# Per-token sums of squares for the q/k norms, recast as wide ones-matmuls, a ScalarE evacuation and a PE transpose

A Trainium2 kernel in raw Bass, reviewed for correctness before it was run.

## The reference

~~~python
import numpy as np
import jax
import jax.numpy as jnp
def _softmax(x, axis=-1):
    return jax.nn.softmax(x, axis=axis)
def _gelu(x):
    return jax.nn.gelu(x, approximate=True)
def _silu(x):
    return jax.nn.silu(x)
def _sigmoid(x):
    return jax.nn.sigmoid(x)
def _layernorm(x, axis=-1, eps=1e-05):
    m = jnp.mean(x, axis=axis, keepdims=True)
    v = jnp.var(x, axis=axis, keepdims=True)
    return (x - m) / jnp.sqrt(v + eps)
def _scatter_add(tgt, idx, src, axis=0):
    return tgt.at[idx].add(src)
def _segment_sum(src, seg, n):
    return jax.ops.segment_sum(src, seg, n)
kernel_name = 'mk_adaln_d2_jaxref_r8_57b593'
def setup_inputs(seed: int=0):
    np.random.seed(seed)
    _w = jnp.asarray
    def _L0_attn_setup():
        import jax, jax.numpy as jnp
        import numpy as np
        B, T, HID = (2, 256, 256)
        NKH, NVH = (16, 32)
        DK, DV = (128, 128)
        R = NVH // NKH
        KDIM, VDIM = (NKH * DK, NVH * DV)
        CONV_K = 4
        EPS = 1e-06
        def _silu(x):
            return x * jax.nn.sigmoid(x)
        def _l2norm(x, eps=1e-06):
            return x * jax.lax.rsqrt(jnp.sum(x * x, axis=-1, keepdims=True) + eps)
        key = jax.random.key(seed)
        ks = jax.random.split(key, 8)
        w = lambda k, shape, sc=0.02: jax.random.normal(k, shape, jnp.float32) * sc
        return {'hidden_states': jax.random.normal(ks[0], (B, T, HID), jnp.float32), 'W_qkvz': w(ks[1], (HID, 2 * KDIM + 2 * VDIM)), 'W_ba': w(ks[2], (HID, 2 * NVH)), 'conv_w': w(ks[3], (2 * KDIM + VDIM, CONV_K), 0.1), 'dt_bias': jnp.ones((NVH,), jnp.float32), 'A_log': jax.random.normal(ks[4], (NVH,), jnp.float32), 'norm_weight': jnp.ones((DV,), jnp.float32), 'W_out': w(ks[5], (VDIM, HID))}
    _L0_attn_in = _L0_attn_setup()
    def _L0_ffn_setup():
        import jax, jax.numpy as jnp
        import numpy as np
        DIM = 256
        HID = 704
        ZERO_POINT = 128.0
        def _qlinear(x, wq, scale):
            W = (wq.astype(jnp.float32) - ZERO_POINT) * scale[:, None]
            return jnp.einsum('bsd,hd->bsh', x, W)
        key = jax.random.key(seed)
        ks = jax.random.split(key, 7)
        B, S = (4, 256)
        sg = jax.random.uniform(ks[1], (HID,)) * (0.02 / np.sqrt(DIM)) + 0.0001
        su = jax.random.uniform(ks[3], (HID,)) * (0.02 / np.sqrt(DIM)) + 0.0001
        sd = jax.random.uniform(ks[5], (DIM,)) * (0.02 / np.sqrt(HID)) + 0.0001
        return {'x': jax.random.normal(ks[0], (B, S, DIM), dtype=jnp.float32), 'wq_gate': jax.random.randint(ks[2], (HID, DIM), 0, 32, dtype=jnp.int32), 's_gate': sg, 'wq_up': jax.random.randint(ks[4], (HID, DIM), 0, 32, dtype=jnp.int32), 's_up': su, 'wq_down': jax.random.randint(ks[6], (DIM, HID), 0, 32, dtype=jnp.int32), 's_down': sd}
    _L0_ffn_in = _L0_ffn_setup()
    _L0_c = _w((lambda *s: np.random.randn(*s).astype(np.float32) * 0.05)(4, 256))
    _L0_wmod = _w((lambda *s: np.random.randn(*s).astype(np.float32) * 0.05)(256, 6 * 256) * 256 ** (-0.5))
    def _L1_attn_setup():
        import jax, jax.numpy as jnp
        import numpy as np
        HIDDEN = 256
        NUM_HEADS = 16
        HEAD_DIM = HIDDEN // NUM_HEADS
        key = jax.random.key(seed)
        ks = jax.random.split(key, 5)
        scale = 1.0 / np.sqrt(HIDDEN)
        x = jax.random.normal(ks[0], (2, 256, HIDDEN), dtype=jnp.float32)
        wq = jax.random.normal(ks[1], (HIDDEN, HIDDEN), dtype=jnp.float32) * scale
        wk = jax.random.normal(ks[2], (HIDDEN, HIDDEN), dtype=jnp.float32) * scale
        wv = jax.random.normal(ks[3], (HIDDEN, HIDDEN), dtype=jnp.float32) * scale
        wo = jax.random.normal(ks[4], (HIDDEN, HIDDEN), dtype=jnp.float32) * scale
        return {'x': x, 'wq': wq, 'wk': wk, 'wv': wv, 'wo': wo}
    _L1_attn_in = _L1_attn_setup()
    def _L1_ffn_setup():
        import math
        import jax, jax.numpy as jnp
        import numpy as np
        DIM = 256
        RANK = 8
        B, T = (4, 512)
        def _orthogonal(key, n):
            a = jax.random.normal(key, (n, n), dtype=jnp.float32)
            q, r = jnp.linalg.qr(a)
            q = q * jnp.sign(jnp.diagonal(r))[None, :]
            return q
        key = jax.random.key(seed)
        kx, kf = jax.random.split(key)
        x = jax.random.normal(kx, (B, T, DIM), dtype=jnp.float32)
        fkeys = jax.random.split(kf, RANK)
        factors = jnp.stack([_orthogonal(fkeys[r], DIM) * (r + 1) ** (-0.5) for r in range(RANK)])
        bias = jnp.zeros((DIM,), dtype=jnp.float32)
        return {'x': x, 'factors': factors, 'bias': bias}
    _L1_ffn_in = _L1_ffn_setup()
    _L1_c = _w((lambda *s: np.random.randn(*s).astype(np.float32) * 0.05)(4, 256))
    _L1_wmod = _w((lambda *s: np.random.randn(*s).astype(np.float32) * 0.05)(256, 6 * 256) * 256 ** (-0.5))
    _d = {'L0_attn_hidden_states': _L0_attn_in['hidden_states'], 'L0_attn_W_qkvz': _L0_attn_in['W_qkvz'], 'L0_attn_W_ba': _L0_attn_in['W_ba'], 'L0_attn_conv_w': _L0_attn_in['conv_w'], 'L0_attn_dt_bias': _L0_attn_in['dt_bias'], 'L0_attn_A_log': _L0_attn_in['A_log'], 'L0_attn_norm_weight': _L0_attn_in['norm_weight'], 'L0_attn_W_out': _L0_attn_in['W_out'], 'L0_ffn_wq_gate': _L0_ffn_in['wq_gate'], 'L0_ffn_s_gate': _L0_ffn_in['s_gate'], 'L0_ffn_wq_up': _L0_ffn_in['wq_up'], 'L0_ffn_s_up': _L0_ffn_in['s_up'], 'L0_ffn_wq_down': _L0_ffn_in['wq_down'], 'L0_ffn_s_down': _L0_ffn_in['s_down'], 'L0_c': _L0_c, 'L0_wmod': _L0_wmod, 'L1_attn_wq': _L1_attn_in['wq'], 'L1_attn_wk': _L1_attn_in['wk'], 'L1_attn_wv': _L1_attn_in['wv'], 'L1_attn_wo': _L1_attn_in['wo'], 'L1_ffn_factors': _L1_ffn_in['factors'], 'L1_ffn_bias': _L1_ffn_in['bias'], 'L1_c': _L1_c, 'L1_wmod': _L1_wmod}
    _x0 = _d['L0_attn_hidden_states']
    _d['L0_attn_hidden_states'] = jax.random.normal(jax.random.fold_in(jax.random.key(seed), 1), (4, 256, 256), dtype=_x0.dtype)
    del _x0
    return _d
def reference(L0_attn_hidden_states, L0_attn_W_qkvz, L0_attn_W_ba, L0_attn_conv_w, L0_attn_dt_bias, L0_attn_A_log, L0_attn_norm_weight, L0_attn_W_out, L0_ffn_wq_gate, L0_ffn_s_gate, L0_ffn_wq_up, L0_ffn_s_up, L0_ffn_wq_down, L0_ffn_s_down, L0_c, L0_wmod, L1_attn_wq, L1_attn_wk, L1_attn_wv, L1_attn_wo, L1_ffn_factors, L1_ffn_bias, L1_c, L1_wmod):
    def _L0_attn_ref(hidden_states, W_qkvz, W_ba, conv_w, dt_bias, A_log, norm_weight, W_out):
        import jax, jax.numpy as jnp
        import numpy as np
        B, T, HID = (2, 256, 256)
        NKH, NVH = (16, 32)
        DK, DV = (128, 128)
        R = NVH // NKH
        KDIM, VDIM = (NKH * DK, NVH * DV)
        CONV_K = 4
        EPS = 1e-06
        def _silu(x):
            return x * jax.nn.sigmoid(x)
        def _l2norm(x, eps=1e-06):
            return x * jax.lax.rsqrt(jnp.sum(x * x, axis=-1, keepdims=True) + eps)
        Bv, Tv = hidden_states.shape[:2]
        qkvz = hidden_states @ W_qkvz
        ba = hidden_states @ W_ba
        qkvz = qkvz.reshape(Bv, Tv, NKH, 2 * DK + 2 * R * DV)
        q, k, v, z = jnp.split(qkvz, [DK, 2 * DK, 2 * DK + R * DV], axis=3)
        v = v.reshape(Bv, Tv, NVH, DV)
        z = z.reshape(Bv, Tv, NVH, DV)
        ba = ba.reshape(Bv, Tv, NKH, 2 * R)
        b, a = jnp.split(ba, 2, axis=3)
        b = b.reshape(Bv, Tv, NVH)
        a = a.reshape(Bv, Tv, NVH)
        mixed = jnp.concatenate([q.reshape(Bv, Tv, KDIM), k.reshape(Bv, Tv, KDIM), v.reshape(Bv, Tv, VDIM)], axis=-1)
        xp = jnp.pad(mixed, ((0, 0), (CONV_K - 1, 0), (0, 0)))
        conv = sum((xp[:, j:j + Tv, :] * conv_w[:, j] for j in range(CONV_K)))
        conv = _silu(conv)
        q, k, v = jnp.split(conv, [KDIM, 2 * KDIM], axis=-1)
        q = q.reshape(Bv, Tv, NKH, DK)
        k = k.reshape(Bv, Tv, NKH, DK)
        v = v.reshape(Bv, Tv, NVH, DV)
        beta = jax.nn.sigmoid(b)
        g = -jnp.exp(A_log) * jax.nn.softplus(a + dt_bias)
        alpha = jnp.exp(g)
        q = jnp.repeat(q, R, axis=2)
        k = jnp.repeat(k, R, axis=2)
        q = _l2norm(q) * DK ** (-0.5)
        k = _l2norm(k)
        def step(S, inp):
            q_t, k_t, v_t, a_t, b_t = inp
            S = S * a_t[..., None, None]
            err = jnp.einsum('bhkv,bhk->bhv', S, k_t)
            v_new = (v_t - err) * b_t[..., None]
            S = S + k_t[..., None] * v_new[..., None, :]
            o = jnp.einsum('bhkv,bhk->bhv', S, q_t)
            return (S, o)
        tm = lambda x: jnp.swapaxes(x, 0, 1)
        S0 = jnp.zeros((Bv, NVH, DK, DV), hidden_states.dtype)
        _, o = jax.lax.scan(step, S0, (tm(q), tm(k), tm(v), tm(alpha), tm(beta)))
        o = jnp.swapaxes(o, 0, 1)
        og = o * _silu(z)
        og = og * jax.lax.rsqrt(jnp.mean(og * og, axis=-1, keepdims=True) + EPS) * norm_weight
        return og.reshape(Bv, Tv, VDIM) @ W_out
    def _L0_ffn_ref(x, wq_gate, s_gate, wq_up, s_up, wq_down, s_down):
        import jax, jax.numpy as jnp
        import numpy as np
        DIM = 256
        HID = 704
        ZERO_POINT = 128.0
        def _qlinear(x, wq, scale):
            W = (wq.astype(jnp.float32) - ZERO_POINT) * scale[:, None]
            return jnp.einsum('bsd,hd->bsh', x, W)
        gate = _qlinear(x, wq_gate, s_gate)
        gate = jax.nn.silu(gate)
        up = _qlinear(x, wq_up, s_up)
        return _qlinear(gate * up, wq_down, s_down)
    def _L1_attn_ref(x, wq, wk, wv, wo):
        import jax, jax.numpy as jnp
        import numpy as np
        HIDDEN = 256
        NUM_HEADS = 16
        HEAD_DIM = HIDDEN // NUM_HEADS
        B, S, _ = x.shape
        q = (x @ wq.T).reshape(B, S, NUM_HEADS, HEAD_DIM)
        k = (x @ wk.T).reshape(B, S, NUM_HEADS, HEAD_DIM)
        v = (x @ wv.T).reshape(B, S, NUM_HEADS, HEAD_DIM)
        scores = jnp.einsum('bqhd,bkhd->bhqk', q, k) / np.sqrt(HEAD_DIM).astype(np.float32)
        causal = jnp.tril(jnp.ones((S, S), dtype=bool))
        scores = jnp.where(causal, scores, -jnp.inf)
        att = jax.nn.softmax(scores, axis=-1)
        out = jnp.einsum('bhqk,bkhd->bqhd', att, v).reshape(B, S, HIDDEN)
        return out @ wo.T
    def _L1_ffn_ref(x, factors, bias):
        import math
        import jax, jax.numpy as jnp
        import numpy as np
        DIM = 256
        RANK = 8
        B, T = (4, 512)
        def _orthogonal(key, n):
            a = jax.random.normal(key, (n, n), dtype=jnp.float32)
            q, r = jnp.linalg.qr(a)
            q = q * jnp.sign(jnp.diagonal(r))[None, :]
            return q
        rank = factors.shape[0]
        mixed = jnp.einsum('btd,rde->bte', x, factors)
        mixed = mixed / math.sqrt(rank) + bias
        return mixed
    x = L0_attn_hidden_states
    mod = (_silu(L0_c) @ L0_wmod).reshape(L0_c.shape[0], 6, 1, -1)
    sa, ca, ga, sb, cb, gb = (mod[:, 0], mod[:, 1], mod[:, 2], mod[:, 3], mod[:, 4], mod[:, 5])
    ga = (2 * (ga >= 0) - 1) * jnp.maximum(jnp.abs(ga), 0.25)
    gb = (2 * (gb >= 0) - 1) * jnp.maximum(jnp.abs(gb), 0.25)
    h = _layernorm(x, axis=-1) * (1 + ca) + sa
    x = x + ga * _L0_attn_ref(h, L0_attn_W_qkvz, L0_attn_W_ba, L0_attn_conv_w, L0_attn_dt_bias, L0_attn_A_log, L0_attn_norm_weight, L0_attn_W_out)
    h = _layernorm(x, axis=-1) * (1 + cb) + sb
    x = x + gb * _L0_ffn_ref(h, L0_ffn_wq_gate, L0_ffn_s_gate, L0_ffn_wq_up, L0_ffn_s_up, L0_ffn_wq_down, L0_ffn_s_down)
    mod = (_silu(L1_c) @ L1_wmod).reshape(L1_c.shape[0], 6, 1, -1)
    sa, ca, ga, sb, cb, gb = (mod[:, 0], mod[:, 1], mod[:, 2], mod[:, 3], mod[:, 4], mod[:, 5])
    ga = (2 * (ga >= 0) - 1) * jnp.maximum(jnp.abs(ga), 0.25)
    gb = (2 * (gb >= 0) - 1) * jnp.maximum(jnp.abs(gb), 0.25)
    h = _layernorm(x, axis=-1) * (1 + ca) + sa
    x = x + ga * _L1_attn_ref(h, L1_attn_wq, L1_attn_wk, L1_attn_wv, L1_attn_wo)
    h = _layernorm(x, axis=-1) * (1 + cb) + sb
    x = x + gb * _L1_ffn_ref(h, L1_ffn_factors, L1_ffn_bias)
    return x
_drawn_inputs = setup_inputs
def setup_inputs(seed=0):
    import zlib
    import numpy as np
    out = dict(_drawn_inputs(seed))
    spreads = {'L0_attn_dt_bias': (1.0, 0.6),
     'L0_attn_norm_weight': (1.0, 0.6),
     'L1_ffn_bias': (0.0, 2.0)}
    factors = {'L0_attn_W_qkvz': 7.321,
     'L0_attn_W_ba': 8.0,
     'L0_attn_conv_w': 7.173,
     'L0_attn_A_log': 8.0,
     'L0_attn_W_out': 7.296,
     'L0_ffn_s_gate': 8.0,
     'L0_ffn_s_up': 26.086,
     'L0_ffn_s_down': 8.0,
     'L0_c': 6.902,
     'L0_wmod': 6.865,
     'L1_attn_wq': 8.0,
     'L1_attn_wk': 8.0,
     'L1_attn_wv': 8.0,
     'L1_attn_wo': 8.0,
     'L1_ffn_factors': 64.0,
     'L1_c': 8.0,
     'L1_wmod': 8.0}
    for name, (base, spread) in spreads.items():
        noise = np.random.default_rng([zlib.crc32(name.encode()), seed]).standard_normal(out[name].shape)
        drawn = base * np.exp(spread * noise) if base else spread * noise
        out[name] = jnp.asarray(drawn.astype(out[name].dtype))
    for name, factor in factors.items():
        out[name] = (out[name] * factor).astype(out[name].dtype)
    return out
~~~

## The kernel before

This version passed the check below.

Parts that the change does not touch are left out, as marked.

~~~python
import concourse.bass as bass
from concourse import mybir
from contextlib import ExitStack
import numpy as np
F32 = mybir.dt.float32
BF16 = mybir.dt.bfloat16
F32R = mybir.dt.float32r
I32 = mybir.dt.int32
ALU = mybir.AluOpType
ACT = mybir.ActivationFunctionType
AX = mybir.AxisListType
B, T, D = 4, 256, 256
P = 128
NC = T // P
NT = B * NC
KC = D // P
NKH, R = 16, 2
NVH = NKH * R
DK = 128
CW = 2 * DK + 2 * R * DK
TAPS = 4
BLK = 32
NBLK = P // BLK
HALF = P // 2
SLOTS = NC * NBLK * B * R
HID = 704
HT = (HID + P - 1) // P
HREM = HID - (HT - 1) * P
NH1, HD = 16, 16
RANK = 8
MODS = 6
def build(nc, x_d, wqkvz_d, wba_d, convw_d, dtb_d, alog_d, nw_d, wout_d, wg_d, sg_d, wu_d, su_d, wd_d, sd_d,
# ... lines 33 to 35 left out
    def sem(name):
        if name not in sems:
            sems[name] = outer.enter_context(nc.semaphore(name))
# ... lines 39 to 50 left out
    with outer:
        def sb(name, shape, dt=F32, ctx=outer):
            return ctx.enter_context(nc.sbuf_tensor(name, shape, dt))
        bank = [outer.enter_context(nc.psum_tensor(f"bank{i}", [P, 512], F32)) for i in range(8)]
        alpha_dr = nc.dram_tensor("alpha_scratch", [NVH, B * T], F32, kind="Internal").ap()
        gates_dr = nc.dram_tensor("gates_scratch", [2 * 2, B, D], F32, kind="Internal").ap()
        blkin_dr = nc.dram_tensor("blk_in_scratch", [NBLK, B, NC, R, BLK, BLK], F32, kind="Internal").ap()
        tinv_dr, ttin_dr = (nc.dram_tensor(name, [NBLK, B, NC, R, BLK, BLK], F32, kind="Internal").ap()
# ... lines 59 to 82 left out
        def ln_pool(pool, i):
            pool.wait_ge(sem("ln_mv"), (i + 1) * NT)
            nc.gpsimd.tensor_scalar(vare[:], mv[:, :, 1], 1e-5, None, ALU.add).then_inc(sem("ln_rstd"), 1)
            pool.wait_ge(sem("ln_rstd"), 2 * i + 1)
            nc.gpsimd.tensor_tensor(rstd[:], vare[:], mhalf[:], ALU.pow).then_inc(sem("ln_rstd"), 1)
# ... lines 88 to 110 left out
        with ExitStack() as s0:
# ... lines 112 to 125 left out
            def _(sp):
                for b in range(B):
                    sp.dma_start(x[:, NC * b:NC * (b + 1), :], x_d[b].rearrange("(c p) d -> p c d", p=P)).then_inc(sem("x_in"), 16)
                for l, (c_d, w_d) in enumerate(((c0_d, wmod0_d), (c1_d, wmod1_d))):
                    for k in range(KC):
                        sp.dma_start(cin[:, l, k, :], c_d[:, k * P:(k + 1) * P].rearrange("b p -> p b"), allow_slow_non_contiguous=True).then_inc(sem("c_in"), 16)
                    sp.dma_start(wmod[l][:], w_d.rearrange("(k p) n -> p k n", p=P)).then_inc(sem(f"wmod_in{l}"), 16)
                    if l == 0:
# ... lines 134 to 150 left out
            def _(act):
# ... lines 152 to 163 left out
                nc.scalar.activation(beta[:].rearrange("p t (h r) -> p (t h) r", r=R), ba(0), ACT.Sigmoid).then_inc(sem("beta"), 1)
                nc.scalar.activation(hh[:], hT[:], ACT.Copy).then_inc(sem("hh"), 1)
            @block.vector
            def _(dve):
# ... lines 168 to 177 left out
                for m in (1, 4):
                    v = modT[:, :, m * KC:(m + 1) * KC, :].rearrange("p l k b -> p l (k b)")
                    nc.vector.tensor_scalar(v, v, 1.0, None, ALU.add).then_inc(sem("modT"), 1)
                ln_vector(dve, 0, lambda t: dve.wait_ge(sem("x_in"), 16 * B))
                gc = Chain(dve, "g_chain")
# ... lines 183 to 187 left out
                dve.wait_ge(sem("g_act"), 1)
                nc.vector.tensor_scalar(gw[:], gu[:], 1.0, None, ALU.add).then_inc(sem("gw"), 1)
                dve.wait_ge(sem("gw"), 1)
                gc.after(nc.vector.tensor_scalar(gd[:], gw[:], -1.0, 1e-30, ALU.add, ALU.add))
# ... lines 192 to 203 left out
                ch.after(nc.vector.tensor_scalar(gsign[:], src, 0.0, 2.0, ALU.is_ge, ALU.mult))
                nc.vector.scalar_tensor_tensor(gsign[:], gsign[:], -1.0, gabs[:], ALU.add, ALU.mult).then_inc(sem("gates"), 1)
                dve.wait_ge(sem("hh"), 1)
                nc.vector.tensor_tensor(hl[:], hT[:], hh[:].bitcast(F32), ALU.subtract).then_inc(sem("hl"), 1)
# ... lines 208 to 211 left out
            def _(pe):
# ... lines 213 to 221 left out
                for l in range(2):
                    pe.wait_ge(sem("mrow"), 3 * (l + 1))
                    for m in (0, 1, 3, 4):
                        for k in range(KC):
                            n = m * KC + k
                            last = nc.tensor.transpose(bank[2 + 3 * l][:, n * B:(n + 1) * B], mrow[:, l, n * P:(n + 1) * P], ident[0:B, 0:B])
                    last.then_inc(sem("mod_tr"), 1)
                ln_tensor(pe, 0)
# ... lines 230 to 232 left out
                for t in range(NT):
                    for k in range(KC):
                        last = nc.tensor.matmul(bank[2][:, t * 2 * NVH:(t + 1) * 2 * NVH], hT[:, k, t * P:(t + 1) * P], wba[:, k, :],
                                                start=(k == 0), stop=(k == KC - 1))
                last.then_inc(sem("ba_proj"), 1)
                pe.wait_ge(sem("alpha"), 1)
                for t in range(NT):
                    last = nc.tensor.transpose(bank[6 + t // 4][0:NVH, t % 4 * P:(t % 4 + 1) * P], gx[:, t, :], ident)
                    if t % 4 == 3:
                        last.then_inc(sem("alpha_tr"), 1)
        acc = xn
        with ExitStack() as s1:
            rqk = sb("rqk", [P, KC, 2 * DK], ctx=s1)
            rvz = sb("rvz", [P, KC, 2 * R * DK], ctx=s1)
            wqk = [[sb(f"wqk_{part}{p}", [P, KC, 2 * DK], F32R, ctx=s1) for part in ("hi", "lo")] for p in range(2)]
            wvz = [[sb(f"wvz_{part}{p}", [P, KC, 2 * R * DK], F32R, ctx=s1) for part in ("hi", "lo")] for p in range(2)]
            wo = [sb(f"wo{p}", [P, R, D], ctx=s1) for p in range(2)]
            alb = [sb("alb0", [P, R, B * T], ctx=s1)[:], x[:].rearrange("p t d -> p (t d)").rearrange("p (r n) -> p r n", r=R)]
            cw = [sb(f"cw{p}", [P, 4, TAPS], ctx=s1) for p in range(2)]
            bet = [sb(f"bet{p}", [P, NT, R], ctx=s1) for p in range(2)]
            nw = sb("nw", [P, 1], ctx=s1)
            ones = sb("ones", [P, 1], ctx=s1)
            npow = sb("npow", [P, 4], ctx=s1)
            cqk = sb("cqk", [P, 2, T], ctx=s1)
            sqk = [sb(f"sqk{i}", [P, 2, T], ctx=s1) for i in range(2)]
            sqq = [sb(f"sqq{i}", [P, 2, T], ctx=s1) for i in range(2)]
            cv = sb("cv", [P, R, T], ctx=s1)
            sv = [sb(f"sv{i}", [P, R, T], ctx=s1) for i in range(2)]
            nrm = sb("nrm", [P, B, 4], ctx=s1)
            ss = [sb(f"ss{i}", [P, 4], ctx=s1) for i in range(2)]
            ro = [sb(f"ro{i}", [P, 4], ctx=s1) for i in range(2)]
            rcn = [sb(f"rcn{i}", [P, 2], ctx=s1) for i in range(2)]
            cj = [sb(f"cj{i}", [P, NC, R], ctx=s1) for i in range(2)]
            vsc = [sb(f"vsc{p}", [P, B, 4], ctx=s1) for p in range(2)]
            E1 = sb("E1", [P, R, T], ctx=s1)
            E2 = sb("E2", [P, R, P], ctx=s1)
            BP = [sb(f"BP{p}", [P, B, 6 * R, P], ctx=s1) for p in range(2)]
            Dm = sb("Dm", [SLOTS, BLK, BLK], ctx=s1)
            Tn = sb("Tn", [SLOTS, BLK, BLK], ctx=s1)
            Tt = sb("Tt", [SLOTS, BLK, BLK], ctx=s1)
            tmp = sb("tmp", [SLOTS, 256], ctx=s1)
            U = sb("U", [P, B, NC * R, HALF], ctx=s1)
            UT = sb("UT", [P, B, NC * R, P], ctx=s1)
            A1 = sb("A1", [P, 2 * NC * R, BLK], ctx=s1)
            A2 = sb("A2", [P, 2 * NC * R, HALF], ctx=s1)
            zs = hT[:].rearrange("p k n -> p (k n)").rearrange("p (b c n) -> p b c n", b=B, c=NC)
            Vs = sb("Vs", [P, B, NC, R, DK], ctx=s1)
            R2 = sb("R2", [P, R, DK], ctx=s1)
            Y = sb("Y", [P, NC, R, DK], ctx=s1)
# ... lines 282 to 287 left out
            NTS = 2 + 2 * (BLK - 1)
            def at(kh, b, per, k=0):
                return kh * (B * per) + (b * per + k)
            LEAD_QK, LEAD_GRAM, LEAD_VZ = 2 * B, 2 * B - 1, 3
            NG = NKH * B
            def shift(kh, b, n):
                dk, bb = divmod(b + n, B)
                return kh + dk, bb
            def exists(kh, b, n):
                return not isinstance(kh, int) or 0 <= B * kh + b + n < NG
            PARTS = ((0, hh), (1, hh), (0, hl))
            def pe_qk(kh, p, b, t):
                if t == 0:
                    if b == 0:
                        wait(nc.tensor, "wqk_split", kh + 1)
                    wait(nc.tensor, "conv_qk", at(kh, b, 6))
                for k in range(KC):
                    for n, (w, h) in enumerate(PARTS):
                        last = nc.tensor.matmul(bQK[:, t * T:(t + 1) * T], wqk[p][w][:, k, t * DK:(t + 1) * DK],
                                                h[:, k, b * T:(b + 1) * T], start=(k + n == 0), stop=(k == KC - 1 and n == 2))
                if t == 1:
                    last.then_inc(sem("qk_mm"), 1)
            def pe_gram0(kh, p, b):
                i = b % 2
                wait(nc.tensor, "silu_qk", at(kh, b, 1, 1))
                wait(nc.tensor, "square_qk", at(kh, b, 1, 1))
                wait(nc.tensor, "bp", at(kh, b, 4))
                nc.tensor.matmul(bG1[:], sqk[i][:, 0, 0:P], sqk[i][:].rearrange("p x t -> p (x t)"), start=True, stop=True)
            def pe_gram1(kh, p, b):
                i = b % 2
                nc.tensor.matmul(bG2[:, 0:2 * P].rearrange("p (x t) -> p x t", x=2), sqk[i][:, 0, P:T], sqk[i][:, :, P:T],
                                 start=True, stop=True)
                for q in range(2):
                    for c in range(NC):
                        last = nc.tensor.matmul(bG2[:, 256 + 2 * q + c:257 + 2 * q + c], sqq[i][:, 1 - q, c * P:(c + 1) * P],
                                                ones[:, 0:1], start=True, stop=True)
                last.then_inc(sem("gram"), 1)
            def pe_v(kh, p, b, t):
                if t == 0:
                    if b == 0:
                        wait(nc.tensor, "wvz_split", kh + 1)
                    wait(nc.tensor, "conv_v", at(kh, b, 6))
                    wait(nc.tensor, "silu_z", at(kh, b, 1))
                for k in range(KC):
                    for n, (w, h) in enumerate(PARTS):
                        last = nc.tensor.matmul(bV[:, t * T:(t + 1) * T], wvz[p][w][:, k, t * DK:(t + 1) * DK],
                                                h[:, k, b * T:(b + 1) * T], start=(k + n == 0), stop=(k == KC - 1 and n == 2))
                if t == 1:
                    last.then_inc(sem("v_mm"), 1)
            def pe_z(kh, p, b, c):
                if c == 0:
                    wait(nc.tensor, "conv_v", at(kh, b, 6, 6))
                for k in range(KC):
                    for n, (w, h) in enumerate(PARTS):
                        last = nc.tensor.matmul(bZ[:, c * 256:(c + 1) * 256], h[:, k, b * T + c * P:b * T + (c + 1) * P],
                                                wvz[p][w][:, k, R * DK:2 * R * DK], start=(k + n == 0), stop=(k == KC - 1 and n == 2))
                if c == 1:
                    last.then_inc(sem("z_mm"), 1)
            def pe_vt(kh, p, b, turned):
# ... lines 347 to 349 left out
                for c in range(NC):
                    for h in range(R):
                        n = c * R + h
                        last = nc.tensor.transpose(bVT[:, n * P:(n + 1) * P], sv[b % 2][:, h, c * P:(c + 1) * P], ident)
                last.then_inc(sem("vt"), 1)
            def block_of(p, b, h, x, c, i):
                if c == 0:
# ... lines 357 to 429 left out
            def pe_f(kh, p, b, c):
# ... lines 431 to 438 left out
                if c == 1:
                    last.then_inc(sem("f"), 1)
            def beside(kh, p, b, n):
                k2, b2 = shift(kh, b, n)
                return (k2, (p + (b + n) // B) % 2, b2) if exists(kh, b, n) else None
# ... lines 444 to 490 left out
                    pe_solve(kh, p, b, 2)
                    pe_o(kh, p, b, 0)
                    pe_o(kh, p, b, 1)
                    pe_f(*last, 0)
                    pe_f(*last, 1)
                    if vz:
                        pe_z(*vz, 0)
                        pe_z(*vz, 1)
            def act_tap0(kh, p, b, name, bk, dst, first):
                wait(nc.scalar, name + "_mm", at(kh, b, 1, 1))
                wait(nc.scalar, "silu_" + name, at(kh, b, 1))
                for t in range(2):
                    nc.scalar.activation(dst[:, 1 - t if name == "qk" else t, :], bk[:, t * T:(t + 1) * T], ACT.Copy,
                                         scale=cw[p][:, first + t, TAPS - 1:TAPS]).then_inc(sem("tap0_" + name), 1)
            def act_silu_qk(kh, p, b):
                wait(nc.scalar, "conv_qk", at(kh, b, 6, 6))
                wait(nc.scalar, "gram", at(kh, b, 1, -1))
                wait(nc.scalar, "square_qk", at(kh, b, 1))
                nc.scalar.activation(sqk[b % 2][:], cqk[:], ACT.Silu).then_inc(sem("silu_qk"), 1)
                wait(nc.scalar, "silu_qk", at(kh, b, 1, 1))
                nc.scalar.activation(sqq[b % 2][:], sqk[b % 2][:], ACT.Square).then_inc(sem("square_qk"), 1)
            def act_silu_z(kh, p, b):
                wait(nc.scalar, "z_mm", at(kh, b, 1, 1))
                wait(nc.scalar, "og", at(kh, b, 2, -6))
                nc.scalar.activation(zs[:, b].rearrange("p c n -> p (c n)"), bZ[:], ACT.Silu).then_inc(sem("silu_z"), 1)
            def act_silu_v(kh, p, b):
                wait(nc.scalar, "conv_v", at(kh, b, 6, 6))
                wait(nc.scalar, "vt", at(kh, b, 1, -1))
                nc.scalar.activation(sv[b % 2][:], cv[:], ACT.Silu).then_inc(sem("silu_v"), 1)
            def act_vs(kh, p, b):
                wait(nc.scalar, "vt", at(kh, b, 1, 1))
                wait(nc.scalar, "vpow", kh + 1)
                for c in range(NC):
                    nc.scalar.activation(Vs[:, b, c], bVT[:, c * 256:(c + 1) * 256].rearrange("p (h d) -> p h d", h=R), ACT.Copy,
                                         scale=vsc[p][:, b, 2 + c:3 + c]).then_inc(sem("vs"), 1)
            def act_y(kh, p, b, c):
                n = 0 if c == 0 else 2
                wait(nc.scalar, "x_mm", at(kh, b, 3, n + 1))
                if c == 0:
                    wait(nc.scalar, "o", at(kh, b, 2))
                nc.scalar.activation(Y[:, c], bX[:, n % 2 * 256:n % 2 * 256 + 256].rearrange("p (h d) -> p h d", h=R),
                                     ACT.Copy).then_inc(sem("y"), 1)
            def act_merge(kh, p, g, stage):
                bs = slice(2 * g, 2 * g + 2)
# ... lines 535 to 537 left out
                if stage == 0:
                    nc.scalar.activation(A1[:].rearrange("p s n -> p (s n)"), bU[:, 0:256], ACT.Copy, scale=-1.0).then_inc(sem("u_evac"), 1)
                elif stage == 1:
                    nc.scalar.activation(U[32:64, bs, :, 0:32], level1(slice(32, 64)), ACT.Copy).then_inc(sem("u_evac"), 1)
                    nc.scalar.activation(UT[0:32, bs, :, 32:64], level1(slice(0, 32)), ACT.Copy).then_inc(sem("u_evac"), 1)
                    nc.scalar.activation(UT[64:96, bs, :, 96:128], level1(slice(64, 96)), ACT.Copy).then_inc(sem("u_evac"), 1)
                elif stage == 2:
                    nc.scalar.activation(A2[64:128].rearrange("p s n -> p (s n)"), bU[64:128, :], ACT.Copy, scale=-1.0).then_inc(sem("u_evac"), 1)
                else:
                    nc.scalar.activation(UT[0:64, bs, :, 64:128], bU[0:64, :].rearrange("p (b m n) -> p b m n", b=2, m=NC * R),
                                         ACT.Copy).then_inc(sem("u_evac"), 1)
            def act_ss(kh, p, b):
                wait(nc.scalar, "ro", at(kh, b, 1, -1))
# ... lines 551 to 556 left out
            def act_ogn(kh, p, b):
                wait(nc.scalar, "ro", at(kh, b, 1, 1))
                wait(nc.scalar, "ot", at(kh, b, 1))
                for c in range(NC):
                    for h in range(R):
                        n = c * R + h
                        nc.scalar.activation(ogn[:, c, h, :], og[b % 2][:, c, h, 0:DK], ACT.Copy, scale=ro[b % 2][:, n:n + 1]).then_inc(sem("ogn"), 1)
            def act_split_qk(kh, p):
                wait(nc.scalar, f"qk_in{p}", (kh - p) * 24 + 48)
                wait(nc.scalar, "qk_mm", at(kh - 1, 0, 1))
                nc.scalar.activation(wqk[p][0][:], rqk[:], ACT.Copy).then_inc(sem("wqk_high"), 1)
            def act_split_vz(kh, p):
                wait(nc.scalar, f"vz_in{p}", (kh - p) * 16 + 32)
                wait(nc.scalar, "z_mm", at(kh - 1, 0, 1))
                nc.scalar.activation(wvz[p][0][:], rvz[:], ACT.Copy).then_inc(sem("wvz_high"), 1)
            def act_turn(kh, half):
                wait(nc.scalar, "t_step", kh * NTS + (2 + BLK - 2 if half == 0 else NTS))
                wait(nc.scalar, "t_out1", kh * 32)
                rows = slice(half * BLK // 2, (half + 1) * BLK // 2)
                nc.scalar.activation(Tt[:, :, rows], Tn[:, rows, :].rearrange("s j i -> s i j"), ACT.Copy).then_inc(sem("t_turned"), 1)
            def act_ots(kh, p, b):
                wait(nc.scalar, "ot", at(kh, b, 1, 1))
                wait(nc.scalar, "f", at(kh, b, 1))
                nc.scalar.activation(OTs[:].rearrange("p h c t -> p (h c t)"), bOT[:], ACT.Copy).then_inc(sem("ots"), 1)
            def act_step(kh, p, b):
                qk, vz, vt, last = (beside(kh, p, b, n) for n in (LEAD_QK, LEAD_VZ, LEAD_VZ - 1, -1))
                if last and merges(last[2]):
                    act_ss(*last)
                if qk:
                    act_tap0(*qk, "qk", bQK, cqk, 0)
                if merges(b):
                    if last:
                        act_ogn(*last)
                    act_merge(kh, p, b, 0)
                    if vz:
                        act_tap0(*vz, "v", bV, cv, 2)
                    if last:
                        act_ots(*last)
                    act_merge(kh, p, b, 1)
                    if vz:
                        act_silu_v(*vz)
                    act_merge(kh, p, b, 2)
                    splits(kh, p, b, act_split_qk, act_split_vz)
                    act_merge(kh, p, b, 3)
                    if qk:
                        act_silu_qk(*qk)
                    act_y(kh, p, b, 0)
                    if vz:
                        act_silu_z(*vz)
                    act_y(kh, p, b, 1)
                    if vt:
                        act_vs(*vt)
                else:
                    act_y(kh, p, b, 0)
# ... lines 611 to 626 left out
            def dve_tap(kh, p, b, name, bk, dst, first, s):
                for t in range(2):
# ... lines 629 to 633 left out
                    nc.vector.scalar_tensor_tensor(d, bk[:, t * T:(t + 1) * T - s], cw[p][:, first + t, TAPS - 1 - s:TAPS - s], d,
                                                   ALU.mult, ALU.add).then_inc(sem("conv_" + name), 1)
            def dve_scan(kh, p, b, n):
                if b == 0 and n == 0:
# ... lines 638 to 640 left out
                if n < R:
                    nc.vector.tensor_tensor_scan(E1[:, h, :], alb[p][:, h, b * T:(b + 1) * T], eye[:], 0.0,
                                                 ALU.mult, ALU.add).then_inc(sem("scan"), 1)
                else:
                    nc.vector.tensor_tensor_scan(E2[:, h, :], alb[p][:, h, b * T + P:(b + 1) * T], ident, 0.0,
                                                 ALU.mult, ALU.add).then_inc(sem("scan"), 1)
            def dve_split_qk(kh, p):
                wait(nc.vector, "wqk_high", kh + 1)
                nc.vector.tensor_tensor(wqk[p][1][:], rqk[:], wqk[p][0][:].bitcast(F32), ALU.subtract).then_inc(sem("wqk_split"), 1)
            def dve_split_vz(kh, p):
                wait(nc.vector, "wvz_high", kh + 1)
                nc.vector.tensor_tensor(wvz[p][1][:], rvz[:], wvz[p][0][:].bitcast(F32), ALU.subtract).then_inc(sem("wvz_split"), 1)
            def splits(kh, p, b, split_qk, split_vz):
                if b == 1 and exists(kh + 3, 0, 0):
                    split_qk(kh + 3, 1 - p)
                if b == 0 and kh and exists(kh + 1, 0, 0):
                    split_vz(kh + 1, 1 - p)
            def dve_bet(kh, p):
                src = beta[:, :, kh * R:kh * R + R] if isinstance(kh, int) else beta[:, :, bass.ds(kh * R, R)]
                nc.vector.tensor_copy(bet[p][:], src).then_inc(sem("bet"), 1)
            def dve_wo(kh, p):
                wait(nc.vector, "wo_in", (kh + 1) * 16)
                wait(nc.vector, "nw_scaled", 1)
                nc.vector.tensor_scalar(wo[p][:], wo[p][:], nw[:, 0:1], None, ALU.mult).then_inc(sem("wo_scaled"), 1)
            def dve_scales(kh, p, b):
                i = b % 2
                wait(nc.vector, "gram", at(kh, b, 1, 1))
                wait(nc.vector, "vpow", kh)
                nc.vector.tensor_scalar(nrm[:, b], bG2[:, 256:260], 1e-6, None, ALU.add).then_inc(sem("nrm"), 1)
                wait(nc.vector, "nrm", at(kh, b, 1, 1))
                nc.vector.reciprocal(rcn[i][:], nrm[:, b, 2:4]).then_inc(sem("rcn"), 1)
                wait(nc.vector, "rcn", at(kh, b, 1, 1))
                wait(nc.vector, "bet", kh + 1)
                nc.vector.tensor_tensor(cj[i][:], bet[p][:, NC * b:NC * (b + 1), :], rcn[i][:].unsqueeze(2).broadcast_to([P, NC, R]),
                                        ALU.mult).then_inc(sem("cj"), 1)
            def dve_bp(kh, p, b, c):
                i = b % 2
                if c == 0:
                    wait(nc.vector, "cj", at(kh, b, 1, 1))
                    wait(nc.vector, "scan", at(kh, b, 4, 4))
                for h in range(R):
                    if c == 0:
                        dst = BP[p][:, b].rearrange("p (z n) t -> p z (n t)", z=3)[:, 0:3:2, 2 * h * P:2 * (h + 1) * P]
                        g, e = bG1[:].rearrange("p (x t) -> p x t", x=2), E1[:, h, :].unsqueeze(1).broadcast_to([P, 2, T])
                    else:
                        dst = BP[p][:, b, 2 * R + 2 * h:2 * R + 2 * (h + 1), :]
                        g, e = bG2[:, 0:2 * P].rearrange("p (x t) -> p x t", x=2), E2[:, h, :].unsqueeze(1).broadcast_to([P, 2, P])
                    nc.vector.scalar_tensor_tensor(dst, g, cj[i][:, c, h:h + 1], e, ALU.mult, ALU.mult).then_inc(sem("bp"), 1)
            def dve_r2(kh, p, b):
                wait(nc.vector, "x_mm", at(kh, b, 3, 2))
# ... lines 691 to 699 left out
            def dve_acc(kh, p, b):
                wait(nc.vector, "f", at(kh, b, 1, 1))
                a = acc[:, NC * b:NC * (b + 1), :].rearrange("p c d -> p (c d)")
                wait(nc.vector, "acc", at(kh, b, 1, 1 - B))
                nc.vector.tensor_tensor(a, a, bF[:], ALU.add).then_inc(sem("acc"), 1)
            def dve_step(kh, p, b):
                qk, gram, vz, last = (beside(kh, p, b, n) for n in (LEAD_QK, LEAD_GRAM, LEAD_VZ, -1))
# ... lines 707 to 742 left out
            def pool_vpow(kh, p):
                wait(nc.gpsimd, "nrm", (kh + 1) * B)
                wait(nc.gpsimd, "og", (kh - 1) * B * 2)
                nc.gpsimd.tensor_tensor(vsc[p][:], nrm[:], npow[:].unsqueeze(1).broadcast_to([P, B, 4]), ALU.pow).then_inc(sem("vpow"), 1)
            def pool_ro(kh, p, b):
                wait(nc.gpsimd, "ss", at(kh, b, 4, 4))
                wait(nc.gpsimd, "ogn", at(kh, b, 4, -4))
                nc.gpsimd.tensor_tensor(ro[b % 2][:], ss[b % 2][:], mhalf[:, 0:4], ALU.pow).then_inc(sem("ro"), 1)
            SPLIT = ((0, 8), (8, 19), (19, BLK - 1), (BLK - 1, BLK - 1))
# ... lines 752 to 799 left out
            PER_B = NC * R
# ... lines 801 to 881 left out
            def _(pe):
                pe.wait_ge(sem("const1"), 1)
                for g in range(LEAD_QK):
# ... lines 885 to 887 left out
                    if g:
                        gk, gb = divmod(g - 1, B)
                        pe_gram0(gk, gk, gb)
                        pe_gram1(gk, gk, gb)
                    if 0 <= g - B < LEAD_VZ:
                        if b:
                            for c in range(NC):
                                pe_z(0, 0, b - 1, c)
                        for t in range(2):
                            pe_v(0, 0, b, t)
                        if b:
                            pe_vt(0, 0, b - 1, 0)
                for c in range(NC):
                    pe_z(0, 0, LEAD_VZ - 1, c)
                steps(pe_step, 0, 0)
                for kh in range(1, NKH):
                    steps(pe_step, kh, kh % 2)
                pe_ot(NKH - 1, 1, B - 1, 2 * NG)
                for c in range(NC):
                    pe_f(NKH - 1, 1, B - 1, c)
            @block.scalar
            def _(act):
                act_split_qk(0, 0)
                act_split_vz(0, 0)
                for g in range(LEAD_QK):
                    kh, b = divmod(g, B)
                    if g == 2:
                        act_split_qk(1, 1)
                        act_split_vz(1, 1)
                    act_tap0(kh, kh, b, "qk", bQK, cqk, 0)
                    act_silu_qk(kh, kh, b)
                    if 0 <= g - B < LEAD_VZ:
                        if b:
                            act_silu_z(0, 0, b - 1)
                        act_tap0(0, 0, b, "v", bV, cv, 2)
                        if b:
                            act_vs(0, 0, b - 1)
                        act_silu_v(0, 0, b)
                act_silu_z(0, 0, LEAD_VZ - 1)
                act_split_qk(2, 0)
                act_turn(0, 0)
                act_turn(0, 1)
                steps(act_step, 0, 0)
                for kh in range(1, NKH):
                    steps(act_step, kh, kh % 2)
                act_ogn(NKH - 1, 1, B - 1)
                act_ots(NKH - 1, 1, B - 1)
            @block.vector
            def _(dve):
                dve.wait_ge(sem("const1"), 1)
                dve.wait_ge(sem("nw_in"), 16)
                nc.vector.tensor_scalar(nw[:], nw[:], float(DK) ** 0.5, None, ALU.mult).then_inc(sem("nw_scaled"), 1)
                nc.vector.memset(bU[:], 0.0).then_inc(sem("u_zero"), 1)
                dve_split_qk(0, 0)
                dve_split_vz(0, 0)
                for g in range(LEAD_QK):
                    kh, b = divmod(g, B)
                    if g == 2:
                        dve_split_qk(1, 1)
# ... lines 947 to 989 left out
        def residual(ch, t_out, b, branch, layer, m, mark):
# ... lines 991 to 997 left out
            xv = x[:, NC * b:NC * (b + 1), :]
            nc.vector.tensor_tensor(xv, xv, t_out, ALU.add).then_inc(sem(mark), 1)
        wn1 = sb("wn1", [P, 4, KC, D])
        with ExitStack() as s2:
# ... lines 1002 to 1015 left out
            def _(sp):
# ... lines 1017 to 1019 left out
                for i, (w_d, s_d) in enumerate(((wg_d, sg_d), (wu_d, su_d))):
                    sp.dma_start(wraw[i][:, 0:HT - 1, :], w_d[0:(HT - 1) * P, :].rearrange("(m p) d -> p m d", p=P)).then_inc(sem("ffn_w_in"), 16)
                    sp.dma_start(wraw[i][0:HREM, HT - 1, :], w_d[(HT - 1) * P:HID, :]).then_inc(sem("ffn_w_in"), 16)
                    sp.dma_start(wsc[:, i, 0:HT - 1], s_d[0:(HT - 1) * P].rearrange("(m p) -> p m", p=P), allow_slow_non_contiguous=True).then_inc(sem("ffn_w_in"), 16)
                    sp.dma_start(wsc[0:HREM, i, HT - 1:HT], s_d[(HT - 1) * P:HID].rearrange("(p o) -> p o", o=1)).then_inc(sem("ffn_w_in"), 16)
                sp.dma_start(draw[:], wd_d.rearrange("(m p) d -> p m d", p=P)).then_inc(sem("ffn_w_in"), 16)
                sp.dma_start(wsc[:, 2, 0:KC], sd_d.rearrange("(m p) -> p m", p=P), allow_slow_non_contiguous=True).then_inc(sem("ffn_w_in"), 16)
                for i, w_d in enumerate((wq1_d, wk1_d, wv1_d, wo1_d)):
                    sp.dma_start(wn1[:, i], w_d.rearrange("(m p) d -> p m d", p=P)).then_inc(sem("w1_in"), 16)
# ... lines 1029 to 1032 left out
            def _(dve):
# ... lines 1034 to 1039 left out
                for i in range(2):
                    for m in range(HT):
                        r = rows(m)
                        nc.vector.tensor_scalar(wnat[i][0:r, m, :], wraw[i][0:r, m, :], -128.0, wsc[0:r, i, m:m + 1],
                                                ALU.add, ALU.mult).then_inc(sem("deq"), 1)
                for m in range(KC):
                    nc.vector.tensor_scalar(dnat[:, m, :], draw[:, m, :], -128.0, wsc[:, 2, m:m + 1],
                                            ALU.add, ALU.mult).then_inc(sem("deq"), 1)
                for n in range(2 * HT):
                    th, m = divmod(n, HT)
# ... lines 1050 to 1058 left out
            def _(act):
                ln_scalar(act, 1, 0, 3, 4)
                for n in range(3 * HT):
# ... lines 1062 to 1065 left out
                    if i < 2:
                        nc.scalar.activation(wT[i][:, :, m * P:m * P + r], bk[:, 0:2 * P].rearrange("p (k r) -> p k r", k=2)[:, :, 0:r],
                                             ACT.Copy).then_inc(sem("wT"), 1)
                    else:
                        nc.scalar.activation(dT[0:r, m, :], bk[0:r, 0:D], ACT.Copy).then_inc(sem("wT"), 1)
                for n in range(2 * HT):
                    th, m = divmod(n, HT)
# ... lines 1073 to 1116 left out
        with ExitStack() as s3:
# ... lines 1118 to 1123 left out
            VE = 2 * HD
            v1 = sb("v1", [P, NT, NH1, VE], ctx=s3)
            NBUF, NBT, GR = 8, 8, 4
# ... lines 1127 to 1136 left out
            NBH = B * NH1
            HS = float(HD) ** -0.5
            NG = B * NH1 // GR
# ... lines 1140 to 1171 left out
            def _(dve):
                ln_vector(dve, 2, lambda t: None)
                dve.wait_ge(sem("split"), 5)
                nc.vector.tensor_reduce(sel[:], split[:], AX.X, ALU.add).then_inc(sem("sel"), 1)
                dve.wait_ge(sem("sel"), 1)
                for n in range(2 * 2 * KC):
                    th, i, m = n // 4, n // 2 % 2, n % 2
                    src, cols = bank[4 + n % 4][:], slice(th * 512, (th + 1) * 512)
                    if i == 0:
                        dve.wait_ge(sem("q1_act"), 3 * th + m + 1)
                        nc.vector.tensor_scalar(qp[:, m, 1, cols], src, sel[:, 1:2], None, ALU.mult).then_inc(sem("qk1_dve"), 1)
                    elif m == 1:
                        dve.wait_ge(sem("qk1_mm"), n + 1)
# ... lines 1185 to 1193 left out
                def masked(n):
# ... lines 1195 to 1198 left out
                    for c, (lo, hi) in enumerate(((0, P), (P, 3 * P))):
                        nc.vector.tensor_tensor_reduce(prob[:, n % NBUF, lo:hi], bank[rg][:, lo:hi], amask[:, lo:hi], 1.0, 1e30,
                                                       ALU.add, ALU.min, mn[:, b, i, c:c + 1]).then_inc(sem("masked"), 1)
                def turned_copy(n):
                    dve.wait_ge(sem("pt_mm"), n + 1)
# ... lines 1204 to 1233 left out
            def _(act):
                for n in range(4 * KC):
                    i, k = divmod(n, KC)
                    act.wait_ge(sem("w1tr"), n + 1)
                    nc.scalar.activation(wT1[:, i, k, :], bank[2 + n % 2][:, 0:D], ACT.Copy, scale=-HS if i == 0 else 1.0).then_inc(sem("w1T"), 1)
                ln_scalar(act, 2, 1, 0, 1)
                act.wait_ge(sem("sel"), 1)
                for n in range(2 * 2 * KC):
                    th, i, m = n // 4, n // 2 % 2, n % 2
                    src, cols = bank[4 + n % 4][:], slice(th * 512, (th + 1) * 512)
                    if i == 0:
                        act.wait_ge(sem("qk1_mm"), n + 1)
                        nc.scalar.activation(qp[:, m, 0, cols], src, ACT.Copy, scale=sel[:, 0:1]).then_inc(sem("q1_act"), 1)
                    elif m == 0:
                        act.wait_ge(sem("qk1_mm"), n + 1)
                        nc.scalar.activation(kp[:, m, cols], src, ACT.Copy).then_inc(sem("q1_act"), 1)
                act.wait_ge(sem("v10"), 1)
                for b in range(1, B, 2):
                    act.wait_ge(sem("v1_mm"), b + 1)
                    for par in range(2):
                        dst, src = v1_half(b, par)
                        nc.scalar.activation(dst, src, ACT.Copy).then_inc(sem("v1_act"), 1)
                def exponents(n):
                    b, i, m, par, rg, h = head(n)
# ... lines 1258 to 1261 left out
                for k in range(NG + 1):
                    for j in range(GR):
                        if k < NG:
                            exponents(GR * k + j)
                        if k >= 1 and j < 2:
                            n = GR * (k - 1) + 2 * j + 1
                            act.wait_ge(sem("pt_mm"), n + 1)
                            wait(act, "pv", n // GR - 1)
                            nc.scalar.activation(probT[:, n % NBT, :], bank[5][:, 0:3 * P], ACT.Copy).then_inc(sem("pt1"), 1)
            @block.tensor
            def _(pe):
# ... lines 1273 to 1415 left out
_INS = ['L0_attn_hidden_states', 'L0_attn_W_qkvz', 'L0_attn_W_ba', 'L0_attn_conv_w', 'L0_attn_dt_bias', 'L0_attn_A_log',
# ... lines 1417 to 1419 left out
def kernel(**inputs):
# ... lines 1421 to 1424 left out
    for name in _INS:
        a = np.ascontiguousarray(inputs[name])
        arrays[f"in_{name}"] = a
        args.append(nc.dram_tensor(f"in_{name}", a.shape, mybir.dt.from_np(a.dtype), kind="ExternalInput").ap())
    args.append(nc.dram_tensor("out_x", (B, T, D), F32, kind="ExternalOutput").ap())
# ... lines 1430 to 1433 left out
~~~

## The change

The sums of squares over the head dimension were four matmuls with `sqq` as the stationary operand and a single ones column as the moving one, so each loaded 128 columns of weights for one column of output. The new version makes a 32-column ones block the stationary operand and streams `sqq`, so that the four (q or k, chunk) sums fill the four 32-partition quadrants of `bG2[:, 256:384]`. ScalarE copies that square to `sums`, and one PE transpose puts it into `bG2[:, 384:512]`, where every 32nd column is a per-token sum. The sums are issued ahead of the Gram matmuls so that the ScalarE copy runs beside them.

~~~diff
--- before.py
+++ after.py
@@ -250,9 +250,10 @@
             alb = [sb("alb0", [P, R, B * T], ctx=s1)[:], x[:].rearrange("p t d -> p (t d)").rearrange("p (r n) -> p r n", r=R)]
             cw = [sb(f"cw{p}", [P, 4, TAPS], ctx=s1) for p in range(2)]
             bet = [sb(f"bet{p}", [P, NT, R], ctx=s1) for p in range(2)]
             nw = sb("nw", [P, 1], ctx=s1)
-            ones = sb("ones", [P, 1], ctx=s1)
+            ones = sb("ones", [P, BLK], ctx=s1)
+            sums = sb("sums", [P, P], ctx=s1)
             npow = sb("npow", [P, 4], ctx=s1)
             cqk = sb("cqk", [P, 2, T], ctx=s1)
             sqk = [sb(f"sqk{i}", [P, 2, T], ctx=s1) for i in range(2)]
             sqq = [sb(f"sqq{i}", [P, 2, T], ctx=s1) for i in range(2)]
@@ -311,18 +312,20 @@
                 i = b % 2
                 wait(nc.tensor, "silu_qk", at(kh, b, 1, 1))
                 wait(nc.tensor, "square_qk", at(kh, b, 1, 1))
                 wait(nc.tensor, "bp", at(kh, b, 4))
+                for n in range(2 * NC):
+                    q, c = divmod(n, NC)
+                    last = nc.tensor.matmul(bG2[n * BLK:(n + 1) * BLK, 2 * P:3 * P], ones[:], sqq[i][:, 1 - q, c * P:(c + 1) * P],
+                                            start=True, stop=True)
+                last.then_inc(sem("sums_mm"), 1)
                 nc.tensor.matmul(bG1[:], sqk[i][:, 0, 0:P], sqk[i][:].rearrange("p x t -> p (x t)"), start=True, stop=True)
             def pe_gram1(kh, p, b):
                 i = b % 2
                 nc.tensor.matmul(bG2[:, 0:2 * P].rearrange("p (x t) -> p x t", x=2), sqk[i][:, 0, P:T], sqk[i][:, :, P:T],
                                  start=True, stop=True)
-                for q in range(2):
-                    for c in range(NC):
-                        last = nc.tensor.matmul(bG2[:, 256 + 2 * q + c:257 + 2 * q + c], sqq[i][:, 1 - q, c * P:(c + 1) * P],
-                                                ones[:, 0:1], start=True, stop=True)
-                last.then_inc(sem("gram"), 1)
+                wait(nc.tensor, "sums", at(kh, b, 1, 1))
+                nc.tensor.transpose(bG2[:, 3 * P:4 * P], sums[:], ident).then_inc(sem("gram"), 1)
             def pe_v(kh, p, b, t):
                 if t == 0:
                     if b == 0:
                         wait(nc.tensor, "wvz_split", kh + 1)
@@ -508,8 +511,11 @@
                 wait(nc.scalar, "square_qk", at(kh, b, 1))
                 nc.scalar.activation(sqk[b % 2][:], cqk[:], ACT.Silu).then_inc(sem("silu_qk"), 1)
                 wait(nc.scalar, "silu_qk", at(kh, b, 1, 1))
                 nc.scalar.activation(sqq[b % 2][:], sqk[b % 2][:], ACT.Square).then_inc(sem("square_qk"), 1)
+            def act_sums(kh, p, b):
+                wait(nc.scalar, "sums_mm", at(kh, b, 1, 1))
+                nc.scalar.activation(sums[:], bG2[:, 2 * P:3 * P], ACT.Copy).then_inc(sem("sums"), 1)
             def act_silu_z(kh, p, b):
                 wait(nc.scalar, "z_mm", at(kh, b, 1, 1))
                 wait(nc.scalar, "og", at(kh, b, 2, -6))
                 nc.scalar.activation(zs[:, b].rearrange("p c n -> p (c n)"), bZ[:], ACT.Silu).then_inc(sem("silu_z"), 1)
@@ -578,9 +584,11 @@
                 wait(nc.scalar, "ot", at(kh, b, 1, 1))
                 wait(nc.scalar, "f", at(kh, b, 1))
                 nc.scalar.activation(OTs[:].rearrange("p h c t -> p (h c t)"), bOT[:], ACT.Copy).then_inc(sem("ots"), 1)
             def act_step(kh, p, b):
-                qk, vz, vt, last = (beside(kh, p, b, n) for n in (LEAD_QK, LEAD_VZ, LEAD_VZ - 1, -1))
+                qk, gram, vz, vt, last = (beside(kh, p, b, n) for n in (LEAD_QK, LEAD_GRAM, LEAD_VZ, LEAD_VZ - 1, -1))
+                if gram:
+                    act_sums(*gram)
                 if last and merges(last[2]):
                     act_ss(*last)
                 if qk:
                     act_tap0(*qk, "qk", bQK, cqk, 0)
@@ -665,9 +673,9 @@
             def dve_scales(kh, p, b):
                 i = b % 2
                 wait(nc.vector, "gram", at(kh, b, 1, 1))
                 wait(nc.vector, "vpow", kh)
-                nc.vector.tensor_scalar(nrm[:, b], bG2[:, 256:260], 1e-6, None, ALU.add).then_inc(sem("nrm"), 1)
+                nc.vector.tensor_scalar(nrm[:, b], bG2[:, 3 * P:4 * P:BLK], 1e-6, None, ALU.add).then_inc(sem("nrm"), 1)
                 wait(nc.vector, "nrm", at(kh, b, 1, 1))
                 nc.vector.reciprocal(rcn[i][:], nrm[:, b, 2:4]).then_inc(sem("rcn"), 1)
                 wait(nc.vector, "rcn", at(kh, b, 1, 1))
                 wait(nc.vector, "bet", kh + 1)
@@ -914,8 +922,10 @@
                     if g == 2:
                         act_split_qk(1, 1)
                         act_split_vz(1, 1)
                     act_tap0(kh, kh, b, "qk", bQK, cqk, 0)
+                    if g:
+                        act_sums((g - 1) // B, (g - 1) // B, (g - 1) % B)
                     act_silu_qk(kh, kh, b)
                     if 0 <= g - B < LEAD_VZ:
                         if b:
                             act_silu_z(0, 0, b - 1)
~~~

## The check

The check is the build for the chip, then a run in the instruction-level simulator with its race detector on. The run must end, and the outputs must be finite and agree with the reference within bounds. The ways it can end:

A. it passes
B. a data race: two accesses to the same memory (SBUF, PSUM or DRAM) that nothing orders, a PSUM bank conflict among them
C. a semaphore race: a wait that different increments can meet, or an increment or clear that is not ordered with a wait and can change what the wait sees
D. deadlock or hang: instructions wait on each other for ever, whether the build finds the cycle, the simulator stops, or the run times out
E. NaN or inf turns up in an output or on the way
F. wrong values: finite, but they differ from the reference by more than the check allows
G. a read of memory that was never written or still holds another tile's data, or an access out of bounds
H. the build refuses the kernel: no space, an operand or instruction that the hardware rules do not allow, or a check of the builder such as low-precision accumulation
I. the chip stops the program with an error

## The review, before the run

**PSUM bank `bG2`, PE against ScalarE (least trusted).** The bank now holds three regions: Gram products in columns 0:256, sums in 256:384 and their transpose in 384:512. The order on PE is:

1. `pe_gram0` writes the four sums blocks, and the last one does `last.then_inc(sem("sums_mm"), 1)`.
2. `pe_gram0` writes `bG1`.
3. `pe_gram1` writes `bG2[:, 0:2 * P]` on all 128 partitions.
4. Only then comes `wait(nc.tensor, "sums", at(kh, b, 1, 1))`, followed by the transpose.

ScalarE's `act_sums` waits for `sums_mm` alone and reads `bG2[:, 2 * P:3 * P]` on all 128 partitions. Its read is therefore released at step 1 and known to be over only at step 4. The matmul of step 3 lies between, with nothing ordering it against the read.

The columns are disjoint, but the bank and all four quadrants are shared. The Trainium skill's PSUM page says that a TensorE write and a ScalarE read collide per bank and 32-partition quadrant, even at disjoint columns.

Does another wait close the gap? In the prologue `pe_gram0(gk, gk, gb)` and `pe_gram1(gk, gk, gb)` are adjacent, and `pe_gram1` opens with the matmul. For g=1, ScalarE runs `act_tap0` for block 1 (needs `qk_mm` ≥ 2, met before gram 0), then `act_sums` for block 0 (needs `sums_mm` ≥ 1). Neither implies that step 3 has finished, and PE takes no ScalarE semaphore between steps 1 and 3. The `bG1` matmul only makes an overlap less likely; it is not an order.

The rest of the kernel respects this rule. In layer 1 VectorE waits for `q1_act` before reading a bank that ScalarE also only reads. The visible merge evacuations divide `bU` by quadrants.

**`bG2` across blocks.** The sums write now precedes the Gram write, but it stands behind `wait(nc.tensor, "bp", at(kh, b, 4))`. That counts all four `bp` of each earlier block, and these follow the `nrm` read on VectorE. Safe.

**`sums` buffer, single copy.** The chain is transpose g, `gram`, `nrm`, `rcn`, `cj`, `bp`, PE's `bp` wait, `sums_mm` g+1, then ScalarE's next write. Safe.

**`sqq` reuse.** `act_silu_qk` waits for `gram` two blocks back, and the sums matmuls precede that increment on PE. Safe.

**Counts.** `sums_mm`, `sums` and `gram` each rise once per block, and every wait on `sums_mm` and `sums` is for block index + 1. The prologue makes seven calls (g = 1 to 7), matching `LEAD_GRAM = 7`; the steps continue from block 7. Each semaphore has one producer engine.

**Deadlock.** In the prologue, `act_sums` for g-1 needs `square_qk` g-1 and `bp` up to g-2, all earlier work. In `act_step` it comes first, so PE must issue `pe_gram0` before anything that needs later ScalarE work of that step. `pe_step` is partly hidden, so a small risk remains.

**Indices.** Block n = 2q + c sits in partitions 32n to 32n+31. After the transpose, column 384 + 32n holds its sums, and `3 * P:4 * P:BLK` picks four columns in the old order. The choice `1 - q` is unchanged.

**Written bits and uninitialised reads.** Every group is a single `start=True` matmul, so cleared bits lose no partial sum. The four blocks fill all of the 128×128 square that is copied. The fill of `ones` is hidden and must cover 32 columns.

**Build rules and space.** Output partitions 0, 32, 64 and 96 with M=32 are legal column tiles. SBUF grows by 636 bytes per partition; the tiles, with those left out of the print, come to roughly 200 KiB, so space is close but probably sufficient.

**Numerics.** The same fp32 products are summed over the same 128 partitions, and the copy and transpose stay fp32.

Chances: A 11%, B 75%, C 1%, D 4%, E 1%, F 1%, G 2%, H 4%, I 1%.

Forecast: B

## The result

The version failed with a data race.

~~~text
PsumBankConflict: PSUM bank conflict (core 0): Activation READ(bank2) and the earlier PE WRITE(bank2) both use PSUM bank 2, partitions 0-31, and nothing orders them: the earlier instruction is PE instruction #98 and engine Activation is only synchronized with PE instructions through #96. Two engines may not access one 2048-byte PSUM bank within the same 32-partition quadrant at the same time, reads included and whether or not their bytes overlap (here partitions 0-127 on PE and 0-127 on Activation): the bank is one single-ported RAM per partition and the hardware does not arbitrate. On trn2 the NEFF runs to completion and NRT reports TRAINIUM_NC_ERROR_TYPE_PSUM_COLLISION (NRT_EXEC_COMPLETED_WITH_ERR, code 1004), a colliding read can return corrupted data and a colliding Activation or DVE write is mostly dropped; measured for every pairing of a PE write, an Activation read or write and a DVE read or write in one block, clean across quadrants and across banks. Order the two with a semaphore wait, or put them on different banks. (neuron-cc's scheduler fences such pairs, in a pass concourse does not run; Tile serializes the accesses to each PSUM bank.)
Prior Instruction I-1642 :  PE Matmult out=[dt.float32@bank2_set:[[512, 128], [1, 256]]] in=[dt.float32@sqk0_set+128:[[512, 128], [256, 2], [1, 128]], dt.float32@sqk0_set+128:[[512, 128], [1, 128]]] start_tensor_calc=True stop_tensor_calc=True tile_size=(128, 128) tile_position=(0, 0) 
Current Instruction I-9455 : ACT Activation wait:S[sums_mm]>=1 out=[dt.float32@sums_set:[[128, 128], [1, 128]]] in=[dt.float32@bank2_set+256:[[512, 128], [1, 128]], 0, 1, 0] func=ActivationFunctionType.Copy  update:S[sums]++1
~~~

## Why

**The fault.** Before the change, the visible code had PE write `bG2` and VectorE read it, and `gram` and `bp` ordered those two. The change adds a third engine, because ScalarE now reads columns 256:384 of that bank through `act_sums`. It also places a PE write to the same bank inside the window in which that read may run.

In code order, PE does the following for one block:

1. The four ones-matmuls write `bG2[n * BLK:(n + 1) * BLK, 2 * P:3 * P]`, and the last does `last.then_inc(sem("sums_mm"), 1)`.
2. `nc.tensor.matmul(bG1[:], ...)` writes another bank. Its 512 fp32 columns fill a bank by themselves.
3. `pe_gram1` writes `bG2[:, 0:2 * P]` on all 128 partitions.
4. `wait(nc.tensor, "sums", at(kh, b, 1, 1))` stands here, followed by the transpose.

ScalarE waits only for `wait(nc.scalar, "sums_mm", at(kh, b, 1, 1))`, then reads all 128 partitions. Its read is released at step 1, and PE learns that it has finished only at step 4. Step 3 lies between, so neither engine waits for the other there.

**How the message follows.** `at(kh, b, 1, 1)` is `kh * 4 + b + 1`, so the printed `S[sums_mm]>=1` belongs to kh=0, b=0. That is the `act_sums` call at g=1 of the prologue.

The prior instruction reads `sqk0_set+128` and writes 256 columns of bank 2, which is the step 3 matmul. It is PE #98, while ScalarE is synchronized through #96. These numbers fit #96 as the last ones-matmul, #97 as the `bG1` matmul and #98 as the Gram matmul.

ScalarE's earlier `act_tap0` for block 1 waits for `qk_mm`. That wait did not help either, or ScalarE would have been synchronized beyond #96. Columns 0:256 and 256:384 do not overlap, but the rule goes by bank and 32-partition quadrant.

**The repair.** None is shown. The smallest one moves a single line (not run):

~~~python
def pe_gram1(kh, p, b):
    i = b % 2
    wait(nc.tensor, "sums", at(kh, b, 1, 1))
    nc.tensor.matmul(bG2[:, 0:2 * P]...)   # unchanged
    nc.tensor.transpose(...)               # unchanged
~~~

`sums` is incremented by the ScalarE read itself, so step 3 would start only after that read has completed. This cures the conflict and does not merely silence the check. The wait passes over one matmul that carries neither a wait nor an increment, so no new circle of waits can arise from it. The `bG1` matmul can still run beside the ScalarE copy, but the `bG2` Gram matmul no longer can.

The later accesses are already ordered. VectorE reads after `gram`, and PE's next writes to `bG2` stand behind `wait(nc.tensor, "bp", at(kh, b, 4))`.

**Lines that have nothing to do with it:** the wider `ones`, the choice of partitions for the four sums, the strided read `bG2[:, 3 * P:4 * P:BLK]` in `dve_scales`, and where `act_sums` sits in ScalarE's own order.

**What is not settled.** The report is for the prologue's first block. The steady steps also call `act_sums`, but most of `pe_step` is left out and no report covers them. Whether the new sums give the right norms, and whether the new waits are free of deadlock to the end, was not run.

## On a chip

It can do harm on the chip. By the Trainium skill's PSUM page, a TensorE write and a ScalarE read in one bank and quadrant at the same time raise `PSUM_COLLISION` even on disjoint columns: the run ends with status 1004, and the colliding read may put wrong data into `sums`. Whether the two really overlap in time here, with the `bG1` matmul in between, is not shown.

## The review in hindsight

The review chose the right letter and named the very pair of instructions. The deciding step was to write PE's order as four steps and see that the read is "released at step 1 and known to be over only at step 4", with a write to the same bank between. It then held the pair against the bank and quadrant rule rather than the columns: "The columns are disjoint, but the bank and all four quadrants are shared." It also looked for another wait that might close the gap, trip g=1 in particular, and that is the trip the tool reported.

One supporting remark is too broad. "The visible merge evacuations divide `bU` by quadrants" does not hold for stage 0, which reads `bU[:, 0:256]` on all partitions. The verdict did not rest on it.

## What to carry to other kernels

When a change gives another engine a read of a PSUM bank, list every access to that bank by any engine that can run between the semaphore that releases the read and the wait that shows it is over. Each such access from another engine needs an order against the read if it shares a 32-partition quadrant, even at disjoint columns. A wait placed just before the instruction that needs the copied data can be too late for an earlier write to the same bank.
